# A change to a kernel

A Trainium2 kernel in raw Bass. Each change is traced through the code before it is run; then its result is given, and at the end why.

## The inputs

From the reference program:

~~~python
kernel_name = 'mk_gnn_preln_d4_gnn_r16_e114c2'
~~~

The reference program's inputs, by name, type and shape:

~~~text
x: float32 [6250, 128]
src: int32 [100000]
dst: int32 [100000]
edge_attr_128: float32 [100000, 128]
edge_attr_3: float32 [100000, 3]
edge_weight: float32 [100000]
L0_gnn_W_self: float32 [128, 128]
L0_gnn_W_neigh: float32 [128, 128]
L0_gnn_bias: float32 [128]
L1_gnn_W1: float32 [128, 128]
L1_gnn_b1: float32 [128]
L1_gnn_W2: float32 [128, 128]
L1_gnn_b2: float32 [128]
L1_gnn_W3: float32 [128, 128]
L1_gnn_b3: float32 [128]
L2_gnn_W_agg: float32 [3, 128, 128]
L2_gnn_W_root: float32 [3, 128, 128]
L2_gnn_b: float32 [3, 128]
L3_gnn_W1: float32 [128, 128]
L3_gnn_as1: float32 [128]
L3_gnn_ad1: float32 [128]
L3_gnn_We1: float32 [3, 128]
L3_gnn_ae1: float32 [128]
L3_gnn_b1: float32 [128]
L3_gnn_g1: float32 [128]
L3_gnn_be1: float32 [128]
L3_gnn_W2: float32 [128, 128]
L3_gnn_as2: float32 [128]
L3_gnn_ad2: float32 [128]
L3_gnn_We2: float32 [3, 128]
L3_gnn_ae2: float32 [128]
L3_gnn_b2: float32 [128]
L3_gnn_g2: float32 [128]
L3_gnn_be2: float32 [128]
L3_gnn_W3: float32 [128, 128]
L3_gnn_as3: float32 [128]
L3_gnn_ad3: float32 [128]
L3_gnn_We3: float32 [3, 128]
L3_gnn_ae3: float32 [128]
L3_gnn_b3: float32 [128]
L3_gnn_g3: float32 [128]
L3_gnn_be3: float32 [128]
~~~

## The kernel

This version passes the check below. Parts that the changes do not touch are left out, as marked.

~~~python
from contextlib import ExitStack
import numpy as np
import concourse.bass as bass
from concourse import mybir
ALU = mybir.AluOpType
ACT = mybir.ActivationFunctionType
F32 = mybir.dt.float32
I32 = mybir.dt.int32
BF16 = mybir.dt.bfloat16
I16 = mybir.dt.int16
U16 = mybir.dt.uint16
AX = mybir.AxisListType
P = 128
N, E, D = 6250, 100000, 128
# ... lines 15 to 22 left out
ET = 784
EPAD = ET * P
HT = 8
BT = 2 * HT
ITERS = ET // BT
# ... lines 28 to 43 left out
NG = ET // HT
RT = -(-E // P)
LT = RT - (NG - 1) * HT
LH = 4
SG = 34
FG = NG - SG
# ... lines 50 to 52 left out
GATHER_LAST_AT = NG - 6
COUNT_FROM = 16
FACTS_AT = COUNT_FROM + NG // 2
# ... lines 56 to 66 left out
WN = 8
MASKW = NT * WN
WINDOWS = ET
STEPS = ET + WINDOWS - 1
SLABW = 64
SLABS = WINDOWS * WN // SLABW
SLAB_WORDS = NT * SLABW
LOAD_REGS = 8
BANKS = 4
FIRST_BANK = 3
PLAN_FROM = 2
STEP_FROM = 9
LEAD = 6
RING = 8
UNIT_TILES = 7
UNITS = NT // UNIT_TILES
UNIT_WORDS = CW * UNIT_TILES
SLOTS = 4
PLANS = -(-(STEPS + 1) // PW)
ALL_PLANS = PLANS + -(-WINDOWS // PW)
AHEAD = 4
def build(nc, a, out):
    ds = bass.ds
    with ExitStack() as ctx:
        def sb(name, shape, dt=F32):
            return ctx.enter_context(nc.sbuf_tensor(name, shape, dt))
        def sem(name):
            return ctx.enter_context(nc.semaphore(name))
        def sems(name, n):
            return [sem(f"{name}{i}") for i in range(n)]
        def dram(name, shape, dt=F32):
            return nc.dram_tensor(name, shape, dt, kind="Internal").ap()
        table = [dram("table0", (NPAD, D)), dram("table1", (NPAD, D))]
        perm_rows = dram("perm_rows", (P, NT * D))
# ... lines 101 to 106 stand in the diff
        al_flat = dram("al_flat", (EPAD,))
        ex_flat = dram("ex_flat", (EPAD,))
        dst_tiles = dram("dst_tiles", (P, ET), I32)
        adjacency = dram("adjacency", (P, SLABS * SLAB_WORDS))
        X = sb("X", [P, NT * D])
        H = sb("H", [P, ACCW])
        GT = sb("GT", [P, 2 * NT * D])
        G, T = GT[:, 0:NT * D], GT[:, NT * D:2 * NT * D]
        acc = sb("acc", [P, ACCW])
        RO = sb("RO", [P, 2 * BT, D])
        rows, onehot = RO[:, 0:BT, :], RO[:, BT:2 * BT, :]
        iota_coli = sb("iota_coli", [P, 1], I32)
        src_t = sb("src_t", [P, ET], I32)
        srchi_t = sb("srchi_t", [P, ET])
        loc_t = sb("loc_t", [P, ET])
        als_bf = sb("als_bf", [P, 3 * NT], BF16)
        shared = sb("shared", [P, 2 * ET + 2 * PW])
        ex_t, als_t = shared[:, 0:ET], shared[:, ET:2 * ET]
        same_s = sb("same_s", [P, ET])
        last_s = sb("last_s", [P, ET])
        seg0_row = sb("seg0_row", [1, ET], I32)
        vecs = sb("vecs", [P, 20 * D])
        mats = sb("mats", [P, 14 * D])
        iota_row = sb("iota_row", [P, D])
        iota_col = sb("iota_col", [P, 1])
        iota_int = sb("iota_int", [P, D], I32)
        ident = sb("ident", [P, P])
        before = sb("before", [P, P])
        ones = sb("ones", [P, P])
        ones_bf = sb("ones_bf", [3, P], BF16)
        pick_keep = sb("pick_keep", [6, P], BF16)
# ... lines 138 to 167 left out
        stage = onehot.rearrange("p a b -> p (a b)")
# ... lines 169 to 290 left out
        scan_rows = onehot.rearrange("p a b -> p (a b)")
# ... lines 292 to 336 left out
        hot_bf = onehot.rearrange("p a b -> p (a b)")[:, 0:BE // 2].bitcast(BF16)\
# ... lines 338 to 371 left out
        def slab(q):
            return H[:, q % 2 * SLAB_WORDS:(q % 2 + 1) * SLAB_WORDS]
        def steps_by(c):
            return max(0, -(-STEPS * (c - STEP_FROM + 1) // (NG - STEP_FROM)))
        def nslabs(c):
            return min(SLABS, (c + 1) * CW // SLABW) - c * CW // SLABW
# ... lines 378 to 394 left out
        edges_in = sems("edges_in", 2)
# ... lines 396 to 425 left out
        onehot_ready = sems("onehot_ready", 2)
# ... lines 427 to 437 left out
        soft_in = sems("soft_in", 2)
# ... lines 439 to 482 left out
        first_in = sem("first_in")
        first_sc = sem("first_sc")
        first_ld = sem("first_ld")
        last_in = sem("last_in")
        last_st = sem("last_st")
        last_fill = sem("last_fill")
        last_ga = sem("last_ga")
        exp_in = sem("exp_in")
        exp_out = sem("exp_out")
        ex_stored = sem("ex_stored")
        ex_loaded = sem("ex_loaded")
        ex_turned = sem("ex_turned")
        carry_in_ready = sem("carry_in_ready")
        carry_rows = sem("carry_rows")
        carry_scanned = sem("carry_scanned")
        carry_cols_out = sem("carry_cols_out")
        edges_counted = sem("edges_counted")
        tiles_compared = sem("tiles_compared")
        tables_ready = sem("tables_ready")
        masked = sem("masked")
        stepped = sem("stepped")
        evacuated = sem("evacuated")
        slabs_moved = sem("slabs_moved")
        units_in = sems("units_in", SLOTS)
        units_used = sem("units_used")
        sums_copied = sem("sums_copied")
        means_ready = sem("means_ready")
        means_used = sem("means_used")
        last_in_rows = sem("last_in_rows")
        rows_in = units_in + back_in + [last_in_rows]
        out_ready = sem("out_ready")
# ... lines 514 to 519 stand in the diff
                return (c // 2, True) if c % 2 else (SG + c // 2, False)
            return c, False
        step_of = {taken(c)[0]: c for c in range(NG)}
        def multiplied_by(k, c):
            return multiplied[c % 2], c // 2 + 1 + turn[k] * ITERS
        def real_tiles(g):
            return LT if g == NG - 1 else HT
        def gathers_of_layer(h):
            return 16 * (ITERS * HT - (HT - LH if h else 0))
        def gathered_by(k, g):
            missing = 16 * (HT - LH) if g == NG - 1 else 0
            return gathered[g % 2], (g // 2 + 1) * (16 * HT) - missing + pass_of[k] * gathers_of_layer(g % 2)
        def end_gathered_by(k):
            return gathered_end, 16 * (LT - LH) * (pass_of[k] + 1)
        def gather_signal(g, j):
            return gathered_end if g == NG - 1 and j >= LH else gathered[g % 2]
        def staged_by(l, g):
            return staged_out[g % 2], 16 * (g // 2 + 1 + l * SG // 2)
        def hold(eng):
            eng.nop(nofuse=True)
        def stepper(eng, own):
            count = {}
            def step(ins, s=own):
                count[s] = count.get(s, 0) + 1
                ins.then_inc(s, 1)
                eng.wait_ge(s, count[s])
            return step
        ctx.enter_context(nc.allow_non_contiguous_dma(reason="a few hundred single words at the start"))
        block = ctx.enter_context(nc.Block())
        @block.sync
        def _(sp):
# ... lines 551 to 553 left out
            def edges_by_tile(q, to, name):
                head, to = (NB - 1) * TB * P, blocks_of(to)
                load(edges_in[q], to[:, 0:NB - 1, :], a[name][0:head].rearrange("(b t c) -> t b c", t=TB, c=P))
                for t, n in ((0, 96), (96, E // P - (NB - 1) * TB - 96)):
                    load(edges_in[q], to[t:t + n, NB - 1, :],
                         a[name][head + t * P:head + (t + n) * P].rearrange("(t c) -> t c", c=P))
                t = E // P - (NB - 1) * TB
                load(edges_in[q], to[t:t + 1, NB - 1, 0:E % P], a[name][E // P * P:E].unsqueeze(0))
# ... lines 562 to 605 left out
                sp.wait_ge(p_turned, NCH)
                sp.wait_ge(table_stored, 16 * NCH)
                sp.wait_ge(pads_set, 3)
                edge_words(loads, attr_late, attr_words, 3)
                for l in range(3):
                    load(loads, we_bc[:, l * 3 * D:(l + 1) * 3 * D],
                         a[f"L3_gnn_We{l + 1}"].rearrange("(o c) f -> o (c f)", o=1).broadcast_to([P, 3 * D]))
                    load(loads, ae_bc[:, l * D:(l + 1) * D], a[f"L3_gnn_ae{l + 1}"].unsqueeze(0).broadcast_to([P, D]))
            def store_edge_rows():
                sp.wait_ge(flats_ready, 1)
                for q in range(7):
                    sp.dma_start(flat_bf[q, :].rearrange("(p j) -> p j", p=P), bf[:, q, :] if q < 6 else lo_bf)\
                        .then_inc(flats_stored, 16)
                sp.dma_start(dst_tiles, dst_ti).then_inc(flats_stored, 16)
            def distances(p):
                wait(sp, z_ready[0], p - DIST_SLOTS + 1)
                n = min(PW, E - p * PW)
                sp.dma_start(dist_slot(p)[:, 0:n], a["edge_weight"][p * PW:p * PW + n].unsqueeze(0).broadcast_to([P, n]))\
                    .then_inc(dist_in[p % DIST_SLOTS], 16)
            def store_softs(p):
                sp.wait_ge(soft_made, p + 1)
                sp.dma_start(soft_rows[:, p * PW:(p + 1) * PW], soft_slot(p)).then_inc(soft_stored[p % 2], 16)
            def filter_transfers():
                for c in range(NG + 1):
                    if c == NCH - 1:
                        store_edge_rows()
                    if c == NCH + 1:
                        late_inputs()
                    if c > 0:
                        for p in pieces_of(c - 1):
                            store_softs(p)
# ... lines 637 to 642 stand in the diff
                sp.dma_start(half(soft, h), soft_rows[:, ds(i * BE + h * HE, HE)]).then_inc(soft_in[h], 16)
            def attributes(i, h):
                wait(sp, msg_ready, i * 2 + h - 1)
                e = i * BE + h * HE
                tiles = HT if not isinstance(i, int) else min(HT, (E - e) // P)
                sp.dma_start(half(attr, h)[:, 0:tiles * D].rearrange("p (t f) -> p t f", f=D),
                             a["edge_attr_128"][ds(e, tiles * P), :].rearrange("(t p) f -> p t f", p=P))\
                    .then_inc(attr_in[h], 16)
                if tiles < HT:
                    e += tiles * P
                    sp.dma_start(half(attr, h)[0:E - e, tiles * D:(tiles + 1) * D], a["edge_attr_128"][e:E, :])\
                        .then_inc(attr_in[h], 16)
            def store_products(i, h):
                if real(i):
                    sp.wait_ge(scan_copied, i * 2 + h + 1)
                    sp.dma_start(prod_rows[ds(i * BE + h * HE, HE), :].rearrange("(t p) f -> p t f", p=P),
                                 half(scan_rows, h).rearrange("p (t f) -> p t f", f=D)).then_inc(prod_stored[h], 16)
            def product_transfers(i):
                for h in range(2):
                    attributes(i, h)
                    if real(i + 1):
                        first_softs(i + 1, h)
                    store_products(i - 2 + h, 1 - h)
                    wait(sp, keep_bc, i * 2 + h - 1)
                    hold(sp)
                    sp.dma_start(half(cut_row, h), flat_bf[0:6, ds(i * BE + h * HE, HE)]).then_inc(cut_in_row[h], 16)
            def store_chunk(k, c, rows3):
# ... lines 670 to 680 stand in the diff
                    for u in range(UNITS):
                        n = ((k - 3) * NCH + c) * UNITS + u
                        if n == 0:
                            sp.wait_ge(nodes_ready, turn[2] * NCH + UNITS)
                        elif n == 1:
                            sp.wait_ge(nodes_ready, (turn[2] + 1) * NCH)
                            sp.wait_ge(h_chunks, 3 * NCH + 2)
                        elif n == 2:
                            sp.wait_ge(h_chunks, 3 * NCH + 9)
                        elif n >= SLOTS:
                            sp.wait_ge(units_used, n - SLOTS + 1)
                        of = adjacency[:, c * CH * 2 * SLAB_WORDS:(c * CH * 2 + nslabs(c)) * SLAB_WORDS]\
                            .rearrange("p (s h d) -> p s h d", h=NT, d=SLABW)
                        sp.dma_start(slot_of(n)[:, 0:nslabs(c)],
                                     of[:, :, u * UNIT_TILES:(u + 1) * UNIT_TILES, :]).then_inc(units_in[n % SLOTS], 16)
            for k in range(K):
                if k in DENSE:
                    load_units(k)
                    continue
                if k == 2:
                    sp.dma_start(key_t.bitcast(I32), dst_tiles).then_inc(slabs_moved, 16)
                for c in range(NCH):
                    sp.wait_ge(h_chunks, k * NCH + c + 1)
                    store_chunk(k, c, H3)
                    if k == 0 and c == 0:
                        scan_inputs()
                if k in GAT:
                    l = k - 5
                    sp.wait_ge(attr_space, l + 1)
                    edge_words(attr_again, attr_att, attr_words, 3)
                    with sp.Fori(0, ITERS) as i:
# ... lines 712 to 715 left out
                    def take_back(g):
                        sp.wait_ge(*staged_by(l, g))
                        if g >= 2:
                            sp.wait_ge(*multiplied_by(k, step_of[g - 2]))
# ... lines 720 to 723 left out
                    for g in range(2):
                        take_back(g)
                    sp.wait_ge(turn_blk, l + 1)
                    sp.dma_start(al_flat.rearrange("(b t c) -> t b c", t=TB, c=P),
                                 turned.rearrange("p (b c) -> p b c", c=P)).then_inc(al_stored, 16)
                    sp.wait_ge(al_stored, 16 * (l + 1))
                    sp.dma_start(Gs[0], al_flat.rearrange("(p j) -> p j", p=P)).then_inc(al_loaded, 16)
                    sp.wait_ge(first_sc, 16 * NT * (l + 1))
                    sp.dma_start(G[:, ET:3 * ET], at_first.rearrange("(p j) c -> p (j c)", p=P)).then_inc(first_ld, 16)
                    sp.wait_ge(exp_out, 2 * l + 1)
                    sp.dma_start(ex_flat.rearrange("(p j) -> p j", p=P), Gs[6]).then_inc(ex_stored, 16)
                    sp.wait_ge(ex_stored, 16 * (l + 1))
                    sp.dma_start(turned.rearrange("p (b c) -> p b c", c=P),
                                 ex_flat.rearrange("(b t c) -> t b c", t=TB, c=P)).then_inc(ex_loaded, 16)
                    sp.wait_ge(last_in, l + 1)
                    sp.dma_start(at_last.rearrange("(p j) c -> p (j c)", p=P), H[:, 0:2 * ET]).then_inc(last_st, 16)
                    for g in range(2, SG // 2):
                        take_back(g)
                    sp.wait_ge(last_fill, l + 1)
                    sp.dma_start(G, perm_rows).then_inc(perm_loaded, 16)
                    for g in range(SG // 2, SG):
                        take_back(g)
                if k == 0:
                    for p in range(DIST_SLOTS):
                        distances(p)
                    neighbour_edges()
                    sp.wait_ge(zeros_ready, 1)
                    sp.dma_start(at_first.rearrange("(p j) c -> p (j c)", p=P), acc[:, 0:2 * ET]).then_inc(zeros_stored, 16)
                    other_inputs()
                    filter_transfers()
# ... lines 754 to 760 stand in the diff
                    sp.wait_ge(flats_stored, 16 * 8)
                    for h in range(2):
                        sp.wait_ge(soft_stored[h], 16 * NG)
                    for h in range(2):
                        first_softs(0, h)
                    for i in range(2):
                        product_transfers(i)
                    with sp.Fori(2, ITERS - 1) as i:
                        product_transfers(i)
                    product_transfers(ITERS - 1)
                    for m in range(BODY_HALVES - 3, BODY_HALVES):
                        store_products(m // 2, m % 2)
            for c in range(NCH):
                sp.wait_ge(out_ready, c + 1)
                last_tile = min((c + 1) * CH, NT - 1)
                if last_tile > c * CH:
                    sp.dma_start(out[c * CH * P:last_tile * P, :].rearrange("(t p) f -> p t f", p=P),
                                 X3[:, c * CH:last_tile, :]).then_inc(out_stored, 16)
            sp.dma_start(out[(NT - 1) * P:N, :], X3[0:NLAST, NT - 1, :]).then_inc(out_stored, 16)
            sp.wait_ge(out_stored, 16 * NCH)
        @block.gpsimd
        def _(pool):
            step = stepper(pool, consts)
            step(pool.iota(iota_int[:], pattern=[[1, D]], base=0, channel_multiplier=0))
            step(pool.iota(iota_coli[:], pattern=[[0, 1]], base=0, channel_multiplier=1))
            step(pool.memset(ones[:], 1.0))
            step(pool.memset(ident[:], 0.0))
            step(pool.affine_select(out=ident[:], in_=ident[:], compare_op=ALU.not_equal, fill=1.0, base=0,
                                    pattern=[[-1, P]], channel_multiplier=1))
            step(pool.affine_select(out=before[:], in_=ones[:], compare_op=ALU.is_gt, fill=0.0, base=0,
# ... lines 791 to 793 left out
            for k in GATHERED:
                pool.wait_ge(table_stored, 16 * table_parts[k])
                def gathers(i, h):
                    if k == 1:
                        wait(pool, msg_ready, i * 2 + h - 1)
                    else:
                        wait(pool, multiplied[h], i + turn[k] * ITERS)
# ... lines 801 to 816 left out
                def group(l, g):
# ... lines 818 to 821 left out
                    if g < 2:
                        pool.wait_ge(multiplied[g], turn[k] * ITERS)
                    elif g < SG + 2:
                        pool.wait_ge(*staged_by(l, g - 2))
                    else:
                        pool.wait_ge(*multiplied_by(k, step_of[g - 2]))
# ... lines 828 to 833 left out
                if k in GAT:
                    l = k - 5
                    for g in range(NG):
# ... lines 837 to 848 left out
        def _(s):
# ... lines 850 to 881 left out
            def copy_windows(k, c):
                done = turn[k] * NCH
# ... lines 884 to 890 left out
            def copy_ranks(k):
                done = turn[k] * NCH
                if k == 0:
                    s.wait_ge(facts_done, 1)
                for h in range(2):
                    s.wait_ge(added[h], (turn[k] + 1) * (ITERS * HT))
# ... lines 897 to 904 left out
                for c in range(NCH - 2, NCH + 1):
                    after_ranks(k, c)
                if k in GAT:
                    deviation(var_col, scale_col)
            def after_ranks(k, c):
                if k == 0:
                    normalize(k + 1, c)
            def normalize(k, c):
                if 0 <= c < NCH:
                    inverse_deviation(k, c)
                if 1 <= c <= NCH:
                    normalized_rows(k, c - 1)
            done_regs = [s.alloc_register(f"done{j}") for j in range(LOAD_REGS)]
            done_held = [s.alloc_register(f"done_held{j}") for j in range(LOAD_REGS)]
            def evacuations():
                s.wait_ge(tables_ready, 1)
                s.wait_ge(table_stored, 16 * table_parts[2])
                s.wait_ge(evacuated, AHEAD)
                for w in range(WINDOWS):
                    if w % LOAD_REGS == 0:
                        s.load(done_regs, done_row[:, w:w + LOAD_REGS])
                        for held, r in zip(done_held, done_regs):
                            s.reg_alu(held, r, 1, ALU.max)
                        steps_done = [s.snap(r, min_val=1, max_val=STEPS) for r in done_held]
                    if w % WN == 0 and w // WN >= 2:
                        s.wait_ge(slabs_moved, 16 * (w // WN))
                    s.wait_ge(stepped, steps_done[w % LOAD_REGS])
                    at = w % (2 * WN) // WN * SLAB_WORDS + w % WN * WN
                    to = H[:, at:at + SLAB_WORDS].rearrange("p (h d) -> p h d", d=SLABW)[:, :, 0:WN]
                    bank_of = (FIRST_BANK + (w + 1) % BANKS) * 512
# ... lines 935 to 940 stand in the diff
                    copy_turned(k, c)
                    s.wait_ge(units_used, (done + c + 1) * UNITS)
                    wait(s, means_ready, done + c - 1)
                    nc.scalar.activation(sums_sb(c), sums_at(c), ACT.Copy).then_inc(sums_copied, 1)
                    if k == 4:
                        normalize(5, c - 1)
                if k == 4:
                    for c in range(NCH - 1, NCH + 1):
                        normalize(5, c)
            def copy_perm(m):
                w = min(PERM_BLOCKS, NT - m * PERM_BLOCKS) * D
                s.wait_ge(perm_turned, m + 1)
                if m == 0:
                    s.wait_ge(flats_stored, 16 * 8)
                nc.scalar.activation(G[:, m * PERM_BLOCKS * D:m * PERM_BLOCKS * D + w], perm_ps[:, 0:w], ACT.Copy)\
                    .then_inc(perm_copied, 1)
            def softplus_products():
                copy_turned(1, 0)
                for c in range(NCH):
                    if c + 1 < NCH:
                        copy_turned(1, c + 1)
                    s.wait_ge(ln_in, c + 1)
                    step(nc.scalar.activation(flat(G, c), flat(G, c), ACT.Exp))
                    nc.scalar.activation(flat(G, c), flat(G, c), ACT.Ln, bias=1.0).then_inc(ln_out, 1)
                    normalize(2, c - 1)
                normalize(2, NCH - 1)
                normalize(2, NCH)
            def product_slot(i, h):
                scan_copy(*((i, 0) if h else (i - 1, 1)))
                if real(i + 1):
# ... lines 971 to 991 left out
            def filter_pass():
# ... lines 993 to 995 left out
                for c in range(NG):
# ... lines 997 to 1065 left out
        def _(pe):
# ... lines 1067 to 1125 left out
            def to_nodes(k):
                done = turn[k] * NCH
# ... lines 1128 to 1168 left out
            def count_nodes(q):
                h = q % 2
                pe.wait_ge(count_ready[h], q // 2 + 1)
                for j in range(HT):
                    last = mm(counts_ps, lo_digit[:, h, j, :], hi_digit[:, h, j, :], start=(q == 0 and j == 0),
                              stop=(q == NG - 1 and j == HT - 1))
# ... lines 1175 to 1186 left out
            def windows_free(k, s):
                if s >= 3:
                    c, b = divmod(s - 3, 2)
                    pe.wait_ge(added[c % 2], c // 2 * HT + (b + 1) * 4 + turn[k] * (ITERS * HT))
# ... lines 1191 to 1193 left out
                    last = mm(counted_ps[:, 0:plan_width(p)], ones_tiles, compared(b)[:, 0:plan_width(p)],
                              start=(b == 0), stop=(b == NB - 1))
                last.then_inc(edges_counted, 1)
            def open_banks():
                pe.wait_ge(tables_ready, 1)
                for b in range(BANKS):
                    bank = (FIRST_BANK + b) * 512
                    last = mm(PS[:, bank:bank + MASKW], ones_bf[:], zeros_bf, start=True, stop=True)
                last.then_inc(evacuated, AHEAD)
            window_regs = [pe.alloc_register(f"window{j}") for j in range(LOAD_REGS)]
            window_held = [pe.alloc_register(f"window_held{j}") for j in range(LOAD_REGS)]
            window_of = []
            window_banks = PS[:, FIRST_BANK * 512:(FIRST_BANK + BANKS) * 512]
            def adjacency_step(i):
                if i % LOAD_REGS == 0:
                    pe.load(window_regs, window_row[:, i:i + LOAD_REGS])
                    for held, r in zip(window_held, window_regs):
                        pe.reg_alu(held, r, 1, ALU.max)
                    window_of[:] = [pe.snap(r, min_val=1, max_val=WINDOWS) for r in window_held]
                turn_of = window_of[i % LOAD_REGS]
                bank_at = pe.snap(turn_of % BANKS * 512, min_val=0, max_val=(BANKS - 1) * 512)
                pe.wait_ge(evacuated, turn_of)
                pe.wait_ge(masked, i + 1)
                mm(window_banks[:, ds(bank_at, MASKW)], lo_slot(i), mask_slot(i), start=False, stop=True,
                   skip_group_check=True).then_inc(stepped, 1)
            def first_filter(p):
                pe.wait_ge(rbf_ready, p + 1)
                wait(pe, soft_made, p - 1)
                mm(filter_bank(p), mat(M["W1"]), dist_slot(p), start=True, stop=True).then_inc(z_ready[0], 1)
            def edge_pass(k):
# ... lines 1224 to 1230 stand in the diff
                        if c == NG - 1 and j == LH:
                            last.then_inc(multiplied_first, 1)
                            pe.wait_ge(*end_gathered_by(k))
                        r = h * HT + j
                        last = mm(window_at(k, c, j), rows[:, r, :], onehot[:, r, :], start=True, stop=True)
                    last.then_inc(multiplied[h], 1)
                    if k == 2:
                        for m in chunks_beside(c - 1):
                            multiply_rows(k, m)
                        for m in chunks_beside(c):
                            turn_rows(k, m)
                    elif 1 <= c <= NCH:
                        multiply_rows(k, c - 1)
                    if k == 0 and c < NCH:
                        turn_rows(k, c)
                    if k == 0:
                        if COUNT_FROM < c <= FACTS_AT:
                            for q in range(2):
                                count_nodes(2 * (c - 1 - COUNT_FROM) + q)
                        if c == FACTS_AT + 2:
                            sum_facts()
                        if PERM_FROM < c <= PERM_FROM + PERMS:
                            turn_perms(c - 1 - PERM_FROM)
                        if c == LATE + 1:
                            sum_inputs()
                        for p in pieces_of(c):
                            first_filter(p)
                    if k == 2:
                        if 0 <= c - PLAN_FROM < ALL_PLANS:
                            count_tiles(c - PLAN_FROM)
# ... lines 1261 to 1271 left out
                        for j in range(UNIT_TILES):
                            t = u * UNIT_TILES + j
                            if c == 0 and (j == 0 or t % CH == 0):
                                pe.wait_ge(h_chunks, k * NCH + t // CH + 1)
                            last = mm(sums_at(c).rearrange("p (s d) -> p s d", d=SLABW), of[:, t, :],
                                      slot_of(n)[:, 0:nslabs(c), j, :], start=(t == 0), stop=(t == NT - 1))
                        last.then_inc(units_used, 1)
                def means(c):
                    pe.wait_ge(sums_copied, done + c + 1)
                    wait(pe, means_used, done + c)
                    for j in range(len(tiles_of(c))):
                        last = mm(means_at(c)[:, j * D:(j + 1) * D], sums_sb(c)[:, j * D:(j + 1) * D], seg_matrix[k],
                                  start=True, stop=True)
                    last.then_inc(means_ready, 1)
                for c in range(NCH):
                    wait(pe, sums_copied, done + c - 1)
                    add_units(c, range(0, 2))
                    turn_rows(k, c)
                    if c > 0:
                        means(c - 1)
                    add_units(c, range(2, 4))
                    multiply_rows(k, c)
                    add_units(c, range(4, UNITS))
                means(NCH - 1)
            def weighted_pass(k):
                for c in range(NG):
                    g, is_staged = taken(c)
                    h = c % 2
                    if is_staged:
                        pe.wait_ge(back_in[g % 2], 16 * (g // 2 + 3 + (k - 5) * SG // 2))
                        block = back[:, g % 2 * GROUP_WORDS:(g % 2 + 1) * GROUP_WORDS]
# ... lines 1303 to 1309 stand in the diff
                            last.then_inc(multiplied_first, 1)
                            pe.wait_ge(*end_gathered_by(k))
                        o = h * 1024 + j * D
                        last = mm(PS[:, o:o + D], block[:, j * D:(j + 1) * D], onehot[:, h * HT + j, :],
                                  start=True, stop=True)
                    last.then_inc(multiplied[h], 1)
            def second_filter(i, h):
                if real(i):
                    pe.wait_ge(soft_in[h], (i + 1) * 16)
                    wait(pe, start_ready, i * 2 + h - 1)
                    for q in (2 * h, 2 * h + 1):
                        last = mm(bank(q), mat(M["W2"]), soft[:, q * 512:(q + 1) * 512], start=True, stop=True)
                    last.then_inc(z_ready[1], 1)
            def turn_messages(i, h):
                if real(i):
                    pe.wait_ge(msg_ready, i * 2 + h + 1)
                    wait(pe, scan_copied, i * 2 + h - 1)
                    for j in range(h * HT, (h + 1) * HT):
                        last = tr(PS[:, 2048 + j * D:2048 + (j + 1) * D], msg0[:, j * D:(j + 1) * D], ident[:])
                    last.then_inc(msg_turned, 1)
            def spread_cutoffs(i, h, pick, after, to, done):
                if real(i):
                    pe.wait_ge(cut_in_row[h], (i + 1) * 16)
                    pe.wait_ge(after, i * 2 + h + 1)
                    for q in (2 * h, 2 * h + 1):
                        last = mm(bank(to + q), pick[:], cut_row[:, q * 512:(q + 1) * 512], start=True, stop=True)
                    last.then_inc(done, 1)
            def turn_scans(i, h):
                if real(i):
                    pe.wait_ge(scanned, i * 2 + h + 1)
                    for j in range(h * HT, (h + 1) * HT):
# ... lines 1341 to 1419 left out
        def _(v):
# ... lines 1421 to 1447 left out
            v.wait_ge(edges_in[0], 16 * 4)
# ... lines 1449 to 1454 left out
            def take_src_by_tile():
                v.wait_ge(edges_in[1], 16 * 4)
# ... lines 1457 to 1625 left out
            def make_onehot(k, c):
                h, t = c % 2, c * HT
                iota = iota_row[:] if k == 2 else iota_ps
                tt(onehot[:, h * HT:(h + 1) * HT, :], iota.unsqueeze(1).broadcast_to([P, HT, D]),
                   loc_t[:, t:t + HT].unsqueeze(2).broadcast_to([P, HT, D]), ALU.is_equal).then_inc(onehot_ready[h], 1)
            seg_regs = [v.alloc_register(f"segment{j}") for j in range(HT)]
            def add_group(k, c, t, between=None):
                h, i = c % 2, c // 2
                before_pass = turn[k] * ITERS * HT
                v.load(seg_regs, seg0_row[0:1, t:t + HT])
                first = [v.snap(r, min_val=0, max_val=ACCW - D) for r in seg_regs]
                n = real_tiles(c)
                if c == NG - 1:
                    v.wait_ge(multiplied_first, turn[k] + 1)
                else:
                    v.wait_ge(*multiplied_by(k, c))
                for j in range(n):
                    if c == NG - 1 and j == LH:
                        v.wait_ge(*multiplied_by(k, c))
                    if j == 0:
                        wait(v, added[1 - h], (i + h) * HT + before_pass)
                    else:
                        v.wait_ge(added[h], i * HT + j + before_pass)
                    at = acc[:, ds(first[j], D)]
                    tt(at, at, window_at(k, c, j), ALU.add).then_inc(added[h], 1 if j < n - 1 else HT - n + 1)
                    if between:
                        between(j)
            def edge_pass(k):
                for c in range(2):
                    make_onehot(k, c)
                if k == 0:
                    beside_pass(-1)
                    v.wait_ge(zeros_stored, 16)
                for c in range(NG):
# ... lines 1660 to 1667 stand in the diff
                    if k == 0:
                        if COUNT_FROM <= c < FACTS_AT:
                            for q in range(2):
                                node_digits(2 * (c - COUNT_FROM) + q)
                        if c == FACTS_AT + 1:
                            node_counts()
                        if c == FACTS_AT + 3:
                            node_facts()
                        beside_pass(c)
                        if PERM_FROM <= c < PERM_FROM + PERMS:
                            make_perms(c - PERM_FROM)
                if k == 0:
                    for p in pieces_of(NG - 1):
                        first_softplus(p)
            def edge_keys():
                dst8, digit, own, first = (scan_tmp(G, i) for i in range(4))
                v.wait_ge(slabs_moved, 16)
                step(ts(dst8.bitcast(I32), key_t.bitcast(I32), 3, None, ALU.arith_shift_right))
                step(ts(digit.bitcast(I32), key_t.bitcast(I32), WN - 1, None, ALU.bitwise_and))
                step(copy(own, digit.bitcast(I32)))
                step(copy(first, dst8.bitcast(I32)))
                step(stt(own, srchi_t[:], float(WN), own, ALU.mult, ALU.add))
                step(stt(key_t, first, 512.0, own, ALU.mult, ALU.add))
                step(ts(digit.bitcast(I32), src_t[:], P - 1, None, ALU.bitwise_and))
                step(copy(slo_t, digit.bitcast(I32)))
            def step_constants():
                for q in range(PW // D):
                    step(ts(iota_16[:, q * D:(q + 1) * D], iota_int[:], q * D, None, ALU.add))
                step(memset(zeros_bf, 0.0))
                step(memset(ones_tiles, 1.0))
                step(copy(tile_ints, last_dst))
# ... lines 1699 to 1740 left out
                if 0 <= p < ALL_PLANS:
                    compare_tiles(p)
                if p == ALL_PLANS:
                    plans_done()
            tile_regs = [v.alloc_register(f"tile{j}") for j in range(LOAD_REGS)]
            tile_at = []
            def mask_step(i):
                if i % LOAD_REGS == 0:
                    v.load(tile_regs, tile_row[:, i:i + LOAD_REGS])
                    tile_at[:] = [v.snap(r, min_val=0, max_val=ET - 1) for r in tile_regs]
                t = tile_at[i % LOAD_REGS]
                wait(v, stepped, i - RING + 1)
                ts(lo_slot(i), iota_16[:, 0:D], slo_t[:, ds(t, 1)], None, ALU.is_equal)
                ts(mask_slot(i), iota_16[:, 0:MASKW], window_cols[:, i:i + 1], key_t[:, ds(t, 1)], ALU.add, ALU.is_equal)\
                    .then_inc(masked, 1)
            def gather_and_build():
                made = 0
                def masks_to(n):
                    nonlocal made
                    while made < min(n, STEPS):
                        mask_step(made)
                        made += 1
                for c in range(2):
                    make_onehot(2, c)
                for c in range(NG):
                    begun, ended = steps_by(c - 1), steps_by(c)
                    if c >= STEP_FROM:
                        masks_to(begun + LEAD)
                        add_group(2, c, c * HT,
                                  lambda j: masks_to(begun + LEAD + (ended - begun - LEAD) * (j + 1) // HT))
# ... lines 1771 to 1778 stand in the diff
            def dense_layer(k):
                done = (k - 3) * NCH
                for c in range(NCH):
                    g, x = chunk(acc3 if k == 3 else H3, c), chunk(X3, c)
                    v.wait_ge(means_ready, done + c + 1)
                    step(tt(g, as_tiles(means_at(c)), per_node(rcount, c), ALU.mult), means_used)
                    v.wait_ge(p_product, c + 1 + k * NCH)
                    tt(g, g, as_tiles(product_at(k, c)), ALU.add).then_inc(p_done, 1)
                    v.wait_ge(p_done, c + 1 + k * NCH)
                    step(tt(g, g, vec_nodes(bias_vec[k], len(tiles_of(c))), ALU.add))
                    if k == 3:
                        ts(g, g, 0.0, None, ALU.max).then_inc(h_chunks, 1)
                    else:
                        step(tt(x, g, x, ALU.add))
                        row_moments(c)
                        if c > 0:
                            shift_rows(c - 1, False)
                if k == 4:
                    shift_rows(NCH - 1, False)
            def first_softplus(p):
                v.wait_ge(ln_done[0], p + 1)
                wait(v, soft_stored[p % 2], 16 * (p // 2))
                stt(soft_slot(p), filter_bank(p), bias_cols[:, 0:1], log_slot(p), ALU.add, ALU.max).then_inc(soft_made, 1)
            def node_digits(q):
                h, t = q % 2, q * HT
                wait(v, counted[h], q // 2)
                step(tt(lo_digit[:, h, :, :], iota_ps.unsqueeze(1).broadcast_to([P, HT, D]),
                        lo_t[:, t:t + HT].unsqueeze(2).broadcast_to([P, HT, D]), ALU.is_equal))
                tt(hi_digit[:, h, :, :], iota_ps[:, 0:NT].unsqueeze(1).broadcast_to([P, HT, NT]),
                   hi_t[:, t:t + HT].unsqueeze(2).broadcast_to([P, HT, NT]), ALU.is_equal).then_inc(count_ready[h], 1)
            def node_counts():
                for h in range(2):
                    v.wait_ge(counted[h], NG // 2)
# ... lines 1812 to 1839 left out
            def weighted_pass(k):
                def weight(c, j):
                    t = taken(c)[0] * HT + j
                    return ts(onehot[:, c % 2 * HT + j, :], iota_ps, loc_t[:, t:t + 1], ex_t[:, t:t + 1],
                              ALU.is_equal, ALU.mult)
                for c in range(2):
                    for j in range(real_tiles(c)):
                        last = weight(c, j)
                    last.then_inc(onehot_ready[c], 1)
                for c in range(NG):
                    if c + 2 < NG:
# ... lines 1851 to 1855 left out
                        done[real_tiles(c + 2) - 1].then_inc(onehot_ready[c % 2], 1)
# ... lines 1857 to 1860 left out
            def messages(i, h):
                if real(i):
                    v.wait_ge(attr_in[h], (i + 1) * 16 + (16 if isinstance(i, int) and i == ITERS - 1 and h else 0))
                    if isinstance(i, int) and 2 * i + h == NG - 1:
                        v.wait_ge(*gathered_by(1, NG - 1))
# ... lines 1866 to 1924 left out
            def mean_layer(k):
                v.wait_ge(p_done, (k + 1) * NCH)
                if k == 2:
                    v.wait_ge(slabs_moved, 16 * (SLABS + 1))
                for c in range(NCH):
                    g, t, x = chunk(H3, c), chunk(T3, c), chunk(X3, c)
                    v.wait_ge(nodes_ready, turn[k] * NCH + c + 1)
# ... lines 1932 to 2067 left out
            def attention_layer(k):
                l = k - 5
                for c in range(NCH):
                    g = chunk(H3, c)
                    v.wait_ge(nodes_ready, turn[k] * NCH + c + 1)
# ... lines 2073 to 2162 left out
~~~

## The check

Each version is built for the chip and then run in the instruction-level simulator with its race detector on. The run must end, and the outputs must be finite and agree with the reference within bounds. A version can fail by a data race, a semaphore race, a deadlock, NaN or inf, wrong values, a read of memory that it has not written, or a refusal by the build. The simulator fills memory that was never written with NaN and refuses most reads of bytes that still belong to an earlier tile.

## Change 1, to the kernel above

~~~diff
--- before.py
+++ after.py
@@ -101,6 +101,7 @@
         flat_bf = dram("flat_bf", (7, EPAD), BF16)
         soft_rows = dram("soft_rows", (P, EPAD))
         prod_rows = dram("prod_rows", (EPAD, D))
+        kept = dram("kept", (NG, P, HT * D))
         at_first = dram("at_first", (EPAD, 2))
         at_last = dram("at_last", (EPAD, 2))
         staged = dram("staged", (P, SG * GROUP_WORDS))
@@ -514,6 +515,14 @@
         out_stored = sem("out_stored")
         table_parts = {k: (n + 1) * NCH for n, k in enumerate(GATHERED)}
         turn = {0: 0, 2: 1, 5: 2, 6: 3, 7: 4}
+        hots = {0: 0, 2: ITERS, 5: ITERS + 1, 6: 2 * ITERS + 1, 7: 3 * ITERS + 1}
+        onehot_kept, onehot_in = edges_in, soft_in
+        def kept_after(c):
+            return onehot_kept[c % 2], 16 * 4 + 16 * (c // 2)
+        def back_after(c):
+            return onehot_in[c % 2], 16 * ITERS + 16 * (c // 2)
+        def onehots_of(c):
+            return onehot[:, c % 2 * HT:(c % 2 + 1) * HT, :].rearrange("p t d -> p (t d)")
         pass_of = {k: n for n, k in enumerate(GATHERED)}
         def taken(c):
             if c < 2 * SG:
@@ -637,6 +646,9 @@
                     for p in pieces_of(c):
                         if p + DIST_SLOTS < PIECES:
                             distances(p + DIST_SLOTS)
+                    if 2 <= c < NG:
+                        sp.wait_ge(onehot_ready[c % 2], c // 2 + 1)
+                        sp.dma_start(kept[c], onehots_of(c)).then_inc(onehot_kept[c % 2], 16)
             def first_softs(i, h):
                 wait(sp, z_ready[1], i * 2 + h - 1)
                 hold(sp)
@@ -670,11 +682,10 @@
                 rows_of = slice(tiles_of(c)[0] * P, (tiles_of(c)[-1] + 1) * P)
                 sp.dma_start(table[k % 2][rows_of, :].rearrange("(t p) f -> p t f", p=P), chunk(rows3, c))\
                     .then_inc(table_stored, 16)
-            def store_slabs():
-                for q in range(SLABS):
-                    sp.wait_ge(evacuated, AHEAD + WN * (q + 1))
-                    sp.wait_ge(slabs_moved, 16 * (q + 1))
-                    sp.dma_start(adjacency[:, q * SLAB_WORDS:(q + 1) * SLAB_WORDS], slab(q)).then_inc(slabs_moved, 16)
+            def take_onehots():
+                for c in range(2, NG):
+                    sp.wait_ge(*multiplied_by(2, c - 2))
+                    sp.dma_start(onehots_of(c), kept[c]).then_inc(onehot_in[c % 2], 16)
                 sp.wait_ge(slabs_moved, 16 * (SLABS + 1))
             def load_units(k):
                 for c in range(NCH):
@@ -754,7 +765,7 @@
                     sp.wait_ge(perm_copied, PERMS)
                     sp.dma_start(perm_rows, G).then_inc(perm_stored, 16)
                 if k == 2:
-                    store_slabs()
+                    take_onehots()
                     sp.dma_start(G, perm_rows).then_inc(perm_loaded, 16)
                 if k == 1:
                     sp.wait_ge(perm_stored, 16)
@@ -935,6 +946,10 @@
                     bank = PS[:, bank_of:bank_of + MASKW]
                     nc.scalar.activation(to, bank.rearrange("p (h d) -> p h d", d=WN), ACT.Copy)
                     nc.scalar.activation(bank, bank, ACT.Copy, scale=0.0).then_inc(evacuated, 1)
+                    if w % WN == WN - 1:
+                        q = w // WN
+                        s.wait_ge(evacuated, AHEAD + WN * (q + 1))
+                        s.dma_start(adjacency[:, q * SLAB_WORDS:(q + 1) * SLAB_WORDS], slab(q)).then_inc(slabs_moved, 16)
             def dense_layer(k):
                 done = (k - 3) * NCH
                 for c in range(NCH):
@@ -1224,7 +1239,10 @@
                 for c in range(NG):
                     h, i = c % 2, c // 2
                     pe.wait_ge(*gathered_by(k, c))
-                    pe.wait_ge(onehot_ready[h], i + 1 + turn[k] * ITERS)
+                    if k == 2 and c >= 2:
+                        pe.wait_ge(*back_after(c))
+                    else:
+                        pe.wait_ge(onehot_ready[h], i + 1 + hots[k])
                     for j in range(real_tiles(c)):
                         if j % 4 == 0:
                             windows_free(k, 2 * c + j // 4)
@@ -1303,7 +1321,7 @@
                     else:
                         pe.wait_ge(*gathered_by(k, g))
                         block = rows[:, g % 2 * HT:(g % 2 + 1) * HT, :].rearrange("p a b -> p (a b)")
-                    pe.wait_ge(onehot_ready[h], c // 2 + 1 + turn[k] * ITERS)
+                    pe.wait_ge(onehot_ready[h], c // 2 + 1 + hots[k])
                     pe.wait_ge(added[h], (c // 2) * HT + turn[k] * (ITERS * HT))
                     for j in range(real_tiles(c)):
                         if c == NG - 1 and j == LH:
@@ -1660,8 +1678,13 @@
                     if k == 0 and c > 0:
                         for p in pieces_of(c - 1):
                             first_softplus(p)
+                    if k == 0 and c == NG - 1:
+                        for b in range(2):
+                            v.wait_ge(*kept_after(NG - 2 + b))
                     add_group(k, c, c * HT)
                     if c + 2 < NG:
+                        if k == 0 and c >= 2:
+                            v.wait_ge(*kept_after(c))
                         make_onehot(k, c + 2)
                     if 1 <= c <= NCH:
                         take_product(k, c - 1)
@@ -1771,8 +1794,6 @@
                         masks_to(ended)
                     else:
                         add_group(2, c, c * HT)
-                    if c + 2 < NG:
-                        make_onehot(2, c + 2)
                     for m in chunks_beside(c - 1):
                         take_product(2, m)
                     plan(c)
~~~

### Trace

1. Hunks in order.
   - H1 adds DRAM `kept` (NG, P, HT*D).
   - H2 adds `hots`, aliases `onehot_kept = edges_in` and `onehot_in = soft_in`, thresholds `kept_after` and `back_after`, and view `onehots_of`.
   - H3: in `filter_transfers`, SP stores one-hot groups 2..97.
   - H4 replaces `store_slabs` by `take_onehots` on SP. It loads groups 2..97 and keeps the final `slabs_moved` wait.
   - H5 changes the call.
   - H6: ScalarE issues the slab stores inside `evacuations`.
   - H7 and H8 change PE waits on one-hots.
   - H9 adds vector waits on `kept_after` in pass 0.
   - H10 drops `make_onehot(2, c + 2)`.

2. Constants: ITERS = 784/16 = 49, NG = 98, LT = 782 - 776 = 6. Each `onehot` half is 8 x 128 fp32 per partition, and `kept[c]` is [128, 1024], so the shapes agree. All new transfers are SBUF/DRAM from SP or ScalarE, both fp32. No SBUF is added.

3. `edges_in` counts. `edges_by_tile` issues one load, two in its loop and one tail: 4 loads, value 64. `kept_after(2)` = (edges_in[0], 80), `kept_after(3)` = (edges_in[1], 80), `kept_after(50)` = 64 + 400 = 464, `kept_after(97)` = (edges_in[1], 64 + 768 = 832). Groups 3, 5, ..., 97 are 48 stores, 768. Counts match.

4. Can two kept stores of one parity be in flight? The store of c+2 waits `onehot_ready[c % 2]` for c+2. That one-hot is made only after `v.wait_ge(*kept_after(c))`. For c = 2, group 4 is built after 80 is seen, so store 4 cannot add to that wait. At c = 97 both `kept_after(96)` and `kept_after(97)` are waited. The WAR on `onehot` and the semaphore are both closed by that vector wait.

5. Does pass 0 deadlock? SP trip c waits for softs of pieces c-1, made at the head of vector trip c before its kept wait. Its `distances` wait on `z_ready[0]` needs the PE filter of trip c. That needs `soft_made` through trip c-1's pieces, again at the head of vector trip c. The one-hot for c was made at vector trip c-2. `flats_ready` and `pads_set`, waited by SP ahead of kept stores, have their producers in left-out lines, as does `beside_pass`; no cycle is shown by the printed lines.

6. `soft_in` counts. Layer 1 issues `first_softs` once per iteration and half: 49 x 16 = 784. `back_after(2)` = 800, `back_after(3)` = 800 on the other semaphore, `back_after(97)` = 784 + 768 = 1552. The load of c waits `multiplied_by(2, c - 2)`. For c = 4 this is multiplied[0] >= 2 + 49 = 51, which follows the PE wait for load 2. One load per parity is in flight, and PE has finished reading the half being replaced. Closed.

7. `onehot_ready`: pass 0 gives 49 per parity. Pass 2 now gives one each, and PE waits 1 + 49 = 50. Layer 5 starts at 51 with hots = 50, layer 6 at 100 with 99, layer 7 at 149 with 148. All consistent. Pass-2 values use `iota_row` where pass 0 used `iota_ps`, against `loc_t`. Groups 0 and 1 are still built in place, and every group loaded back was stored under its own `kept[c]`.

8. Now the slab stores. The removed block held three waits per q: `sp.wait_ge(evacuated, AHEAD + WN * (q + 1))`, `sp.wait_ge(slabs_moved, 16 * (q + 1))`, and once the total. The added block keeps the first and issues `s.dma_start(adjacency[...], slab(q)).then_inc(slabs_moved, 16)`. The second wait is gone. Does another ScalarE line replace it? The only candidate is `if w % WN == 0 and w // WN >= 2: s.wait_ge(slabs_moved, 16 * (w // WN))`.

9. First trips. The `key_t` load brings `slabs_moved` to 16. At w = 7, evacuated >= 6 + 8 = 14, and slab 0's store is issued (+16). At w = 8, w // WN = 1, so no wait. At w = 15, evacuated >= 22, and slab 1's store is issued (+16) with nothing waiting for slab 0. At w = 16 the wait is `slabs_moved >= 32`. Outstanding increments are 16 from slab 0 and 16 from slab 1. The wait is meant for slab 0, but any mixture summing to 16 meets it.

10. Does one issuing queue order the two completions? The Trainium skill's DMA page says completion is not FIFO per issuing engine, and that two DMAs in flight sharing one semaphore let a wait pass before the earlier transfer lands, because the later one's engines fill the count. Being on ScalarE's queue therefore does not close it. In the old code slab 1's store waited for 32 first, so only slab 0 could meet 32.

11. Consequence: after the wait, w = 16 writes `at` = 0, the words of slab(0) = slab(2), which slab 0's store may still be reading. The middle repeats this: at w = 400, q = 50, the wait is for 800, meant for slabs 0 to 48, while slab 49's store is already issued after w = 399. It recurs to the last slab, q = 97. The final `16 * (SLABS + 1)` = 1584 on SP is a full total and is sound.

12. Could `stepped` or `evacuated` indirectly order slab 0's completion before slab 1's issue? `evacuated` is incremented by ScalarE copies and PE's opening matmul, `stepped` by PE. Neither waits for `slabs_moved` between w = 8 and w = 15. The store's data side is ordered by the self-wait on `evacuated`, since both ACTIVATEs of the window precede the awaited increment. Only the completion accounting remains open.

13. Weighing: the one-hot round trip is counted correctly and gated per parity. The slab stores lost the wait that made each threshold of `slabs_moved` belong to one DMA. This structure is present on every schedule at w = 16, and the overwrite of H follows from the same ambiguous wait. The forecast is a semaphore race on `slabs_moved`, with a data race on H as its secondary form and an unseen cycle in pass 0 as a small residue.

Verdict before the run: it fails with a semaphore race (chance of passing: 6 in 100).

### Result

The version failed with a semaphore race.

~~~text
SemaphoreRace: Activation (I-21468) waits for semaphore $244 slabs_moved >= 32, which can be met by Activation (I-21390) (incremented it to 32) and also by Activation (I-21441) (incremented it to 48): on hardware the wait may pass after either.
~~~

## Trying a fix

Steps 9 to 11 already find this: I-21468 is the wait for 32 at w = 16, I-21390 slab 0's store, I-21441 slab 1's. The repair restores `slabs_moved >= 16 * (q + 1)` before each ScalarE store, so slab q leaves only after slab q - 1 lands.

~~~diff
--- before.py
+++ after.py
@@ -950,4 +950,5 @@
                         q = w // WN
                         s.wait_ge(evacuated, AHEAD + WN * (q + 1))
+                        s.wait_ge(slabs_moved, 16 * (q + 1))
                         s.dma_start(adjacency[:, q * SLAB_WORDS:(q + 1) * SLAB_WORDS], slab(q)).then_inc(slabs_moved, 16)
             def dense_layer(k):
~~~

The key load supplies 16 for q = 0, and slab q - 1 supplies 16 * (q + 1) afterwards. The wait for 32 at w = 16 thus follows an equal wait made before slab 1's issue, and the last total stays 1584. No cycle appears, because a landing store needs nothing further from ScalarE. No memory or semaphore is added. The residue is a hidden fault in the one-hot round trip, whose counts and printed orderings hold. Chance of passing: 85 in 100.

The patched version passed the check.

The run confirms that `s.wait_ge(slabs_moved, 16 * (q + 1))` cures the fault under the check; the patched version was not run on a chip. It gives up only the overlap of two slab stores. ScalarE still issues the stores and SP still reloads the one-hots. The wait at each slab's first window is now already met by the wait before the preceding store. No printed line shows another place to mend.

## Why change 1 failed

The removed `store_slabs` protected the reuse of `H`: its `sp.wait_ge(slabs_moved, 16 * (q + 1))` let at most one slab store be in flight. The deciding rule is in the message and in the Trainium skill's DMA page: two DMAs in flight on one semaphore can let a wait pass before the earlier lands, and a common issuing queue does not order their completions across the DMA engines. A chip could be harmed (not run): `adjacency` could receive later data.

The trace in hindsight. The forecast was right, and steps 8 to 10 reached the real cause and the exact wait. Step 8 is false in "held three waits per q": the loop held two, and the total wait stood after it and was kept. Step 9 is false in "evacuated >= 6 + 8 = 14" and "evacuated >= 22": `AHEAD` is 4, so the values are 12 and 20; 6 is `LEAD`. Neither slip touches the `slabs_moved` arithmetic. Step 5 left `flats_ready`, `pads_set` and `beside_pass` to left-out lines. The patched version differs by one wait and passed, so under the check the one-hot round trip of steps 3 to 7 holds, though no run tested its hunks alone. The possible overwrite of `H` in step 11 is gone there too.

To carry over. When DMA stores move to another issuing engine, check, for every wait on their shared completion semaphore, that each store it does not count is still ordered after that wait or after the increments it counts; a wait on the data's producer does not keep two stores from being in flight together unless that producer was itself ordered after the earlier store, by its own wait or indirectly through another engine that had waited for it.
